# A change to a kernel

A Trainium2 kernel in raw Bass. Each change is traced through the code before it is run; then its result is given, and at the end why.

## The inputs

From the reference program:

~~~python
kernel_name = 'mk_adj_resnorm_d2_adj_r2_a6fed8'
_drawn_inputs = setup_inputs
def setup_inputs(seed: int=0):
    np.random.seed(seed)
    _w = jnp.asarray
    def _rec_inputs():
        import jax
        import jax.numpy as jnp
        _gk = jax.random.key(seed)
        x = -0.0005207 + 1.001 * jax.random.normal(jax.random.fold_in(_gk, 1), (4096, 128), jnp.float32)
        _a = jax.random.bernoulli(jax.random.fold_in(_gk, 2), 0.000976562, (4096, 4096))
        _a = jnp.logical_or(_a, jnp.swapaxes(_a, -1, -2))
        _a = jnp.logical_or(_a, jnp.eye(4096, dtype=bool))
        adj = _a.astype(jnp.int32)
        return (x, adj)
    x, adj = _rec_inputs()
    def _L0_gnn_setup():
        import jax, jax.numpy as jnp
        import numpy as np
        N = 4096
        D_IN = 128
        D_HID = 128
        D_OUT = 128
        key = jax.random.key(seed)
        k_x, k_a, k_q, k_k, k_v = jax.random.split(key, 5)
        X = jax.random.normal(k_x, (N, D_IN), dtype=jnp.float32)
        A = jax.random.randint(k_a, (N, N), 0, 2, dtype=jnp.int32)
        A = A * (1 - jnp.eye(N, dtype=jnp.int32))
        Wq = jax.random.normal(k_q, (D_IN, D_HID), dtype=jnp.float32) / 10.0
        Wk = jax.random.normal(k_k, (D_IN, D_HID), dtype=jnp.float32) / 10.0
        Wv = jax.random.normal(k_v, (D_IN, D_OUT), dtype=jnp.float32) / 10.0
        return {'X': X, 'A': A, 'Wq': Wq, 'Wk': Wk, 'Wv': Wv}
    _L0_gnn_all = _L0_gnn_setup()
    _L0_gnn_in = {k: v for k, v in _L0_gnn_all.items() if k in ('Wq', 'Wk', 'Wv')}
    del _L0_gnn_all
    def _L1_gnn_setup():
        import jax, jax.numpy as jnp
        import numpy as np
        N = 4096
        D_IN = 128
        D_OUT = 128
        NEG_INF = -9000000000000000.0
        key = jax.random.key(seed)
        k1, k2, k3, k4 = jax.random.split(key, 4)
        node_features = jax.random.normal(k1, (N, D_IN), dtype=jnp.float32)
        adjacency_matrix = jax.random.randint(k2, (N, N), 0, 2, dtype=jnp.int32)
        W = jax.random.normal(k3, (D_OUT, D_IN), dtype=jnp.float32) / np.sqrt(D_IN)
        b_W = jnp.zeros((D_OUT,), dtype=jnp.float32)
        a_vec = jax.random.normal(k4, (2 * D_OUT,), dtype=jnp.float32) / np.sqrt(2 * D_OUT)
        b_a = jnp.zeros((1,), dtype=jnp.float32)
        return {'node_features': node_features, 'adjacency_matrix': adjacency_matrix, 'W': W, 'b_W': b_W, 'a_vec': a_vec, 'b_a': b_a}
    _L1_gnn_all = _L1_gnn_setup()
    _L1_gnn_in = {k: v for k, v in _L1_gnn_all.items() if k in ('W', 'b_W', 'a_vec', 'b_a')}
    del _L1_gnn_all
    return {'x': x, 'adj': adj, 'L0_gnn_Wq': _L0_gnn_in['Wq'], 'L0_gnn_Wk': _L0_gnn_in['Wk'], 'L0_gnn_Wv': _L0_gnn_in['Wv'], 'L1_gnn_W': _L1_gnn_in['W'], 'L1_gnn_b_W': _L1_gnn_in['b_W'], 'L1_gnn_a_vec': _L1_gnn_in['a_vec'], 'L1_gnn_b_a': _L1_gnn_in['b_a']}
def setup_inputs(seed=0):
    import zlib
    import numpy as np
    out = dict(_drawn_inputs(seed))
    spreads = {'L1_gnn_b_W': (0.0, 0.1)}
    factors = {}
    for name, (base, spread) in spreads.items():
        noise = np.random.default_rng([zlib.crc32(name.encode()), seed]).standard_normal(out[name].shape)
        drawn = base * np.exp(spread * noise) if base else spread * noise
        out[name] = jnp.asarray(drawn.astype(out[name].dtype))
    for name, factor in factors.items():
        out[name] = (out[name] * factor).astype(out[name].dtype)
    return out
~~~

## The kernel

This version passes the check below. Parts that the changes do not touch are left out, as marked.

~~~python
from contextlib import ExitStack
import numpy as np
import concourse.bass as bass
from concourse import mybir
F32 = mybir.dt.float32
F16 = mybir.dt.float16
F8 = mybir.dt.float8e4
I32 = mybir.dt.int32
ALU = mybir.AluOpType
ACT = mybir.ActivationFunctionType
AX = mybir.AxisListType.X
P = 128
EPS = 1e-5
SLOPE = 0.2
MAX_EXP = 13.5
MAX_F = 1.7
V_SCALE = 1024.0
FLT_MAX = float(np.finfo(np.float32).max)
NEG = 9e15
CODE_SCALE, CODE_BIAS = 255.0, -254.0
BELOW = 1 - 2.0 ** -11
def graph_layers(nc, x, adj, Wq, Wk, Wv, W, b, a_vec, b_a, out, force_general=False):
    N, D = x.shape
    assert D == P and N == 4096
    T = N // P
    Q = 4
    QUADS = T // Q
    G = 4
    TG = T // G
    GW = TG * P
    HW = GW // 2
    U = 16
    S = G * U
    CW = 1024
    PW = 512
    CHUNKS = N // CW
    PARTS = 4
    LOADS = PARTS * CHUNKS * G
    SLOTS = 8
    NA = 3
    NE = 8
    CODES_AHEAD = 4
    EXPS_AT = (1, 2, 3, 4, 6, 8)
    HALVED = 3
    FIRST = QUADS - 4
    W2_AT, W2_KEPT_AT = (5, 8), (8, 11)
    SPREAD_AT, R_AT = (11, 13), (12, 14)
    ACC_AT, PROJECT_AT, FIN_AT, SQUARE_AT, VARY_AT = 4, 5, 8, 10, 12
    NEXT_HALF = 3
    U_READY, CENTRE_READY, BB_READY, M0_READY, CS_READY = 3, 5, 7, 8, 9
    DEN_READY, ROWS_READY, W2_READY = 10, 12, 13
    DIAG_AT = 40
# ... lines 53 to 62 left out
    with ExitStack() as ctx:
        def sb(name, shape, dt=F32):
            return ctx.enter_context(nc.sbuf_tensor(name, shape, dt))
        def sem(name):
            return ctx.enter_context(nc.semaphore(name))
        banks = ctx.enter_context(nc.psum_tensor("banks", [P, 8, 512], F32))
        bank = [banks[:, i, :] for i in range(8)]
        def wide(i):
            return banks[:, i:i + 2, :].rearrange("p b c -> p (b c)")
        def quad(i):
            return banks[:, i:i + 2, :].rearrange("p b (h c) -> p (b h) c", h=2)
        ps_acc = [[bank[0], bank[1]], [bank[2], bank[3]]]
        ps_y0 = [quad(0), quad(2)] + [quad(2)] * (QUADS - 2)
        ps_xt = [bank[7], bank[4], bank[6]] + [bank[7]] * (QUADS - 3)
        ps_at = [bank[4 + i][:, :].bitcast(F16) for i in range(NA)]
        ps_code = [bank[4 + i][:, :].bitcast(F8).rearrange("p (n b) -> p n b", b=2) for i in range(NA)]
        ps_row = bank[7]
        ps_row2 = bank[6]
        ps_exp = [bank[4 + i][:, 256:256 + 2 * Q].rearrange("p (k q) -> p k q", k=2) for i in range(2)]
        ps_u = bank[5]
        ps_m0 = bank[6]
        ps_cs = bank[3]
        ps_w2 = bank[7]
        ident = sb("ident", [P, P])
        ident16 = sb("ident16", [P, P], F16)
        ones = sb("ones", [P, P])
# ... lines 89 to 104 left out
        e_half = e_sb[:, :, :].rearrange("p k n -> p (k n)").bitcast(F16).rearrange(
            "p (k n h) -> p k n h", k=NE, h=2)
# ... lines 107 to 112 left out
        R = sb("R", [P, 2, GW])
        x_tr = sb("x_tr", [P, 4, Q * P])
        acc_t = sb("acc_t", [P, GW])
# ... lines 116 to 182 left out
        r_ready = sem("r_ready")
# ... lines 184 to 189 left out
        mm_done = sem("mm_done")
        acc_copied = sem("acc_copied")
        half_done = sem("half_done")
        fin_mm = sem("fin_mm")
        rden_ready = sem("rden_ready")
        y_ready = sem("y_ready")
# ... lines 196 to 205 left out
        def wait_xhat(eng, i):
            if i < 2:
                eng.wait_ge(xhat_ready, i + 1)
            else:
                eng.wait_ge(xhat_later, i - 1)
        def group_at(slot, offset):
            g, rest = divmod(slot - offset, U)
            return g - 1 if rest == 0 and 1 <= g < G else None
        def quad_tiles(i):
            return slice(Q * i, Q * (i + 1))
        QW = Q * P
# ... lines 217 to 246 left out
        KEPT = [4 * QUADS, 7 * QUADS]
        SCORED = [16, 10]
        VARIED = [25, 19]
        ROWS = [26, 20]
        def if_general(eng):
            eng.wait_ge(verdict, 14)
            return eng.If(eng.value_load(flag[0:1, 0:1]) != 0)
        def tensor_general(pe):
            made = [0]
            def product(ins):
                made[0] += 1
                ins.then_inc(g_made, 1)
                pe.wait_ge(g_kept, made[0])
            def turned(src):
                for i in range(QUADS):
                    for q in range(Q):
                        ins = nc.tensor.transpose(bank[0][:, q * P:(q + 1) * P], src[:, Q * i + q, :],
                                                  ident[:, :])
                    product(ins)
            def by_rows(w):
                for i in range(QUADS):
                    product(nc.tensor.matmul(bank[0][:, :], w[:, :], xhat_t[:, i * QW:(i + 1) * QW],
                                             start=True, stop=True))
            def by_cols(w, bias_row):
                for i in range(QUADS):
                    for q in range(Q):
                        t = Q * i + q
                        dst = bank[0][:, q * P:(q + 1) * P]
                        ins = nc.tensor.matmul(dst, xhat_t[:, t * P:(t + 1) * P], w[:, :], start=True,
                                               stop=bias_row is None)
                        if bias_row is not None:
                            ins = nc.tensor.matmul(dst, ones[0:1, :], bias_row[:, :], start=False, stop=True)
                    product(ins)
# ... lines 280 to 318 left out
                def keep(dst):
                    kept[0] += 1
                    act.wait_ge(g_made, kept[0])
                    nc.scalar.copy(dst, bank[0][:, :]).then_inc(g_kept, 1)
                def keep_all(dst):
                    for i in range(QUADS):
                        keep(dst(i))
                def cols(buf):
                    return lambda i: buf[:, i * QW:(i + 1) * QW]
                def by_tile(buf):
                    return lambda i: buf[:, Q * i:Q * (i + 1), :].rearrange("p q d -> p (q d)")
# ... lines 330 to 352 left out
        def sync_general(sp):
            with if_general(sp):
                for q in range(2):
                    sp.wait_ge(stored[q], 16 * G)
                sp.dma_start(wq, Wq).then_inc(g_loaded, 16)
                sp.dma_start(wk, Wk).then_inc(g_loaded, 16)
                sp.dma_start(x_sb[:, :, :], x_nat).then_inc(g_loaded, 16)
                sp.dma_start(w_t, W.rearrange("o d -> d o"), allow_slow_non_contiguous=True).then_inc(g_loaded, 16)
                sp.wait_ge(g_loaded, 64)
            for q in range(2):
                sp.wait_ge(stored[q], 16 * G)
        def gpsimd_general(pool):
            with if_general(pool):
                for n in range(2):
                    with pool.Fori(0, T) as t:
                        pool.wait_ge(g_vec[n], ROWS[n] * t + VARIED[n])
                        nc.gpsimd.tensor_tensor(frstd[:, 0, 0:1], frv[:, 0:1], minus_half[:, :],
                                                ALU.pow).then_inc(g_rstd[n], 1)
        def vector_general(dve):
            with if_general(dve):
# ... lines 373 to 376 left out
                        def step(ins):
                            done[0] += 1
                            ins.then_inc(g_vec[n], 1)
                            dve.wait_ge(g_vec[n], ROWS[n] * t + done[0])
# ... lines 381 to 430 left out
                nc.vector.tensor_scalar(s_col[:, :], bank[1][:, 0:T], cs[:, 0:1], None,
                                        ALU.add).then_inc(g_small, 1)
                dve.wait_ge(g_small, 2)
                tiles(1)
        with nc.Block() as block:
            @block.sync
            def _(sp):
                def load_x(i):
                    sp.dma_start(x_sb[:, quad_tiles(i), :], x_t[:, i, :, :]).then_inc(x_loaded[i], 16)
                def load(m):
                    n, part = divmod(m, PARTS)
                    g, c = divmod(n, CHUNKS)
                    k, h = divmod(part, 2)
                    col = c * CW + k * PW
                    if m >= SLOTS:
                        sp.wait_ge(codes_ready, m - SLOTS + 1)
                    sp.dma_start(a_parts[:, m % SLOTS, :, :],
                                 adj_t[:, 2 * g + h, :, col:col + PW]).then_inc(a_loaded[m % SLOTS], 16)
                def store(g, q):
                    if 2 * g + q < 2 * G - 1:
                        sp.wait_ge(out_ready, 2 * g + q + 1)
                    else:
                        sp.wait_ge(out_scaled, 2)
                    sp.dma_start(out_t[:, 2 * g + q, :, :], out_sb[:, quad_tiles(q), :]).then_inc(stored[q], 16)
                load_x(0)
                sp.dma_start(acol[:, :], a_cols, allow_slow_non_contiguous=True).then_inc(avec_loaded, 16)
                load_x(1)
                load(0)
                load_x(2)
                load(1)
                load_x(3)
                load(2)
                load(3)
                for i in range(4, QUADS):
# ... lines 465 to 479 left out
            def _(pool):
# ... lines 481 to 499 left out
                def biases():
                    pool.wait_ge(norm_ready, 1)
                    nc.gpsimd.tensor_scalar(bias[:, 2:3], norm_u[:, :], D ** 0.5, cs[:, 0:1],
                                            ALU.mult, ALU.add).then_inc(bias_ready, 1)
                    nc.gpsimd.tensor_scalar(bias[:, 0:1], norm_u[:, :], (1 - SLOPE) * D ** 0.5, None,
                                            ALU.mult).then_inc(bias_ready, 1)
                    nc.gpsimd.tensor_scalar(bias[:, 1:2], norm_u[:, :], -0.5 * D ** 0.5, float(np.log(V_SCALE)),
                                            ALU.mult, ALU.add).then_inc(bias_ready, 1)
                    pool.wait_ge(bias_ready, 1)
                    nc.gpsimd.tensor_scalar(bias[:, 3:4], bias[:, 2:3], 1 - SLOPE, None,
                                            ALU.mult).then_inc(bias_ready, 1)
                def root(i):
                    if i >= 2:
                        wait_xhat(pool, i - 2)
                        pool.wait_ge(aggr_ready, i - 1)
                        pool.wait_ge(rstd_ready, i - 1)
                        nc.gpsimd.tensor_scalar(rv[:, i % 2, :], mean_var[:, i % 2, :, 1], EPS, None,
                                                ALU.add).then_inc(rv_ready, 1)
                    pool.wait_ge(rv_ready, i + 1)
                    nc.gpsimd.tensor_tensor(rstd[:, i % 2, :], rv[:, i % 2, :],
                                            minus_half[:, :].broadcast_to([P, Q]), ALU.pow).then_inc(rstd_ready, 1)
                def divide(i):
                    pool.wait_ge(rstd_ready, i + 1)
                    nc.gpsimd.tensor_tensor(xhat_st[:, quad_tiles(i), :], xhat_st[:, quad_tiles(i), :],
                                            rstd[:, i % 2, :].unsqueeze(2).broadcast_to([P, Q, D + 2]),
                                            ALU.mult).then_inc(xhat_later, 1)
                def words(i):
                    ts = quad_tiles(i)
                    pool.wait_ge(exps_ready, 3 * i + 3)
                    nc.gpsimd.tensor_scalar(cr_half[:, :, ts, 1], cr_exp[:, :, ts], BELOW, None,
                                            ALU.mult).then_inc(words_ready, 1)
                    pool.wait_ge(words_ready, 2 * i + 1)
                    nc.gpsimd.tensor_tensor(cr_half[:, :, ts, 0], cr_exp[:, :, ts], cr_half[:, :, ts, 1],
                                            ALU.subtract).then_inc(words_ready, 1)
                def features(i, half=None):
                    ts, rs = quad_tiles(i), slice(0, Q)
                    made, kept = feat_ready, parts_ready
                    if half is not None:
                        ts, rs = slice(Q // 2 * half, Q // 2 * (half + 1)), slice(Q // 2 * half, Q // 2 * (half + 1))
                    if half == 0:
                        made, kept = feat_half, parts_half
                    f = feat[:, i % 2, rs, :]
                    n = rs.stop - rs.start
                    pool.wait_ge(exps_ready, 3 * i + 1)
                    wait_xhat(pool, i)
                    if i >= 2:
                        pool.wait_ge(parts_ready, 2 * (i - 1))
                    nc.gpsimd.tensor_tensor(f[:, :, 0:D - 1], xhat[:, ts, 0:D - 1],
                                            v_exp[:, ts].unsqueeze(2).broadcast_to([P, n, D - 1]),
                                            ALU.mult).then_inc(made, 1)
                    nc.gpsimd.tensor_copy(f[:, :, D - 1], v_exp[:, ts]).then_inc(made, 1)
                    pool.wait_ge(made, 2 * i + 2)
                    nc.gpsimd.tensor_copy(fh[:, ts, :], f).then_inc(kept, 1)
                    pool.wait_ge(kept, 2 * i + 1)
                    nc.gpsimd.tensor_tensor(fl[:, ts, :], f, fh[:, ts, :], ALU.subtract).then_inc(kept, 1)
# ... lines 555 to 568 left out
                        pool.wait_ge(stored[q], 16 * g)
                    nc.gpsimd.tensor_tensor(out_sb[:, quad_tiles(q), :], y[:, quad_tiles(q), :],
                                            frstd[:, q, :].unsqueeze(2).broadcast_to([P, Q, D]),
                                            ALU.mult).then_inc(out_ready, 1)
                biases()
                root(0)
                root(1)
                features(0, 0)
                features(0, 1)
                features(1)
                for i in (2, 3):
                    root(i)
                    divide(i)
                words(2)
# ... lines 583 to 603 left out
            def _(act):
# ... lines 605 to 608 left out
                act.dma_start(brow[:, :], b_row).then_inc(biases_loaded, 16)
                def copy_xt(i):
                    act.wait_ge(xt_ready, i + 1)
                    if i >= 4:
                        act.wait_ge(y0_ready, i - 3)
                    nc.scalar.copy(x_tr[:, i % 4, :], ps_xt[i][:, :]).then_inc(xt_copied, 1)
                def keep(i):
                    act.wait_ge(y0_ready, i + 1)
                    nc.scalar.copy(xhat_st[:, quad_tiles(i), :], ps_y0[i][:, :, 0:D + 2]).then_inc(y0_kept, 1)
                def exps(i):
                    ts = quad_tiles(i)
                    if i < 2:
                        act.wait_ge(cols_ready, i + 1)
                        act.wait_ge(bias_ready, 4)
                        act.wait_ge(at_half, i + 1)
                        exp_c, exp_r = ps_exp[i][:, 0, :], ps_exp[i][:, 1, :]
                    else:
                        wait_xhat(act, i)
                        exp_c, exp_r = cr_exp[:, 0, ts], cr_exp[:, 1, ts]
                    nc.scalar.activation(v_exp[:, ts], st_cols[:, ts, 1], ACT.Exp, bias=bias[:, 1:2],
                                         scale=1.0).then_inc(exps_ready, 1)
                    nc.scalar.activation(exp_r, st_cols[:, ts, 0], ACT.Exp, bias=bias[:, 3:4],
                                         scale=1 - SLOPE).then_inc(exps_ready, 1)
                    nc.scalar.activation(exp_c, st_cols[:, ts, 1], ACT.Exp, bias=bias[:, 0:1],
                                         scale=SLOPE - 1).then_inc(exps_ready, 1)
                def rows(g, h, src):
                    act.wait_ge(row_ready, 2 * g + h + 1)
                    if g >= 2:
                        act.wait_ge(p_ready, 2 * U * (g - 1))
                    nc.scalar.copy(R[:, g % 2, h * HW:(h + 1) * HW], src[:, :]).then_inc(r_ready, 1)
                def codes(m):
                    n, part = divmod(m, PARTS)
                    k, h = divmod(part, 2)
                    act.wait_ge(a_loaded[m % SLOTS], 16 * (m // SLOTS + 1))
                    if n >= 2:
                        act.wait_ge(at_ready, 4 * (n - 2) + 2 * (k + 1))
                    nc.scalar.activation(a8[:, n % 2, Q * h:Q * (h + 1), k * PW:(k + 1) * PW],
                                         a_parts[:, m % SLOTS, :, :],
                                         ACT.Relu, bias=code_bias[:, :], scale=CODE_SCALE,
                                         saturate=False).then_inc(codes_ready, 1)
                def copy_acc(g, h):
                    act.wait_ge(mm_done, 2 * U * (g + 1))
                    if g >= 1:
                        act.wait_ge(fin_mm, 2 * g)
                    nc.scalar.copy(acc_t[:, h * HW:(h + 1) * HW], ps_acc[g % 2][h][:, :]).then_inc(acc_copied, 1)
                def squares(g, q):
                    act.wait_ge(y_ready, 2 * g + q + 1)
                    if g >= 1:
                        act.wait_ge(frv_ready, 2 * g + q - 1)
                    for r in range(Q):
                        ins = nc.scalar.activation(junk[:, q, r, :], y[:, Q * q + r, :], ACT.Square,
                                                   accum_out=ss[:, q, r:r + 1])
                    ins.then_inc(ss_ready, 1)
                copy_xt(0)
                copy_xt(1)
                act.wait_ge(consts_ready, 12)
                codes(0)
                exps(0)
                exps(1)
                rows(0, 0, ps_row)
                copy_xt(2)
                codes(1)
                rows(0, 1, ps_row2)
                copy_xt(3)
# ... lines 673 to 691 left out
                        if (g := group_at(slot, SQUARE_AT + NEXT_HALF * q)) is not None:
                            squares(g, q)
                g = G - 1
                act.wait_ge(fin_mm, 2 * g)
                act.wait_ge(half_done, 1)
                nc.scalar.copy(acc_t[:, 0:HW], ps_acc[g % 2][0][:, :]).then_inc(acc_copied, 1)
                squares(g, 0)
                act.wait_ge(half_done, 2)
                for k in range(2):
                    cols = slice(k * HW // 2, (k + 1) * HW // 2)
                    nc.scalar.copy(acc_t[:, HW:GW][:, cols], ps_acc[g % 2][1][:, cols]).then_inc(acc_copied, 1)
                act.wait_ge(frv_ready, 2 * g)
                for r in range(2):
                    act.wait_ge(y_last, r + 1)
                    nc.scalar.activation(junk[:, 1, r, :], y[:, Q + r, :], ACT.Square,
                                         accum_out=ss[:, 1, r:r + 1]).then_inc(ss_ready, 1)
                act.wait_ge(frstd_ready, 2 * G)
                act.wait_ge(stored[1], 16 * g)
# ... lines 710 to 715 left out
            def _(dve):
                done = [0]
                def step(ins, s=vec_const):
                    done[0] += 1
                    ins.then_inc(s, 1)
                    dve.wait_ge(s, done[0])
# ... lines 722 to 727 left out
                dve.wait_ge(pe_const, 2)
                nc.vector.tensor_tensor(m0_t[:, :], ps_m0[:, 0:D], ident[:, :], ALU.add).then_inc(vec_const, 1)
                dve.wait_ge(pe_const, 3)
                nc.vector.tensor_copy(centre_u[:, D:D + 2], ps_u[:, 2:4]).then_inc(vec_const, 1)
# ... lines 732 to 734 left out
                nc.vector.scalar_tensor_tensor(out=bb[:, 0:1], in0=acol[:, 0:1], scalar=acol[:, 1:2], in1=bcol[:, :],
                                               op0=ALU.add, op1=ALU.mult).then_inc(vec_const, 1)
                nc.vector.tensor_tensor(bb[:, 1:2], u[:, 1:2], u[:, 1:2], ALU.mult).then_inc(vec_const, 1)
                done[0] += 2
# ... lines 739 to 747 left out
                def weights2(n):
                    dve.wait_ge(pe_const, 6 + n)
                    if n == 0:
                        step(nc.vector.tensor_copy(w_tc[:, :], ps_w2[:, 0:D]))
                        step(nc.vector.tensor_copy(brow_c[:, :], ps_w2[0:1, D:2 * D]))
                        assert done[0] == ROWS_READY
                    else:
                        step(nc.vector.tensor_copy(w2c_den[:, 0:D], ps_w2[:, 0:D]))
                        assert done[0] == W2_READY
# ... lines 757 to 790 left out
                def divide(i, cols):
                    ins = nc.vector.tensor_tensor(xhat_st[:, quad_tiles(i), cols], ps_y0[i][:, :, cols],
                                                  rstd[:, i % 2, :].unsqueeze(2).broadcast_to(
                                                      [P, Q, cols.stop - cols.start]), ALU.mult)
                    if cols.start == D:
                        ins.then_inc(cols_ready, 1)
                    else:
                        ins.then_inc(xhat_ready, 1)
                def words(i):
                    ts = quad_tiles(i)
                    dve.wait_ge(exps_ready, 3 * i + 3)
                    nc.vector.tensor_scalar(cr_half[:, :, ts, 1], ps_exp[i], BELOW, None,
                                            ALU.mult).then_inc(words_ready, 1)
                    dve.wait_ge(words_ready, 2 * i + 1)
                    nc.vector.tensor_tensor(cr_half[:, :, ts, 0], ps_exp[i], cr_half[:, :, ts, 1],
                                            ALU.subtract).then_inc(words_ready, 1)
                def edges(s, b):
                    g, t = divmod(s, U)
                    k = 2 * s + b
                    if b == 0:
                        dve.wait_ge(at_ready, s + 1)
                        if t == 0:
                            dve.wait_ge(r_ready, 2 * (g + 1))
                        if g == 0 and t % 2 == 0:
                            dve.wait_ge(words_ready, t + 2)
                    if k >= NE:
                        dve.wait_ge(mm_done, k - NE + 1)
                    nc.vector.scalar_tensor_tensor(out=e_sb[:, k % NE, :], in0=R[:, g % 2, :],
                                                   scalar=cr_word[:, 0, 2 * t + b:2 * t + b + 1],
                                                   in1=ps_code[s % NA][:, :, b], op0=ALU.max,
                                                   op1=ALU.mult).then_inc(p_ready, 1)
                def half_edges(s, b, h):
                    k = 2 * s + b
                    if b == 0:
                        dve.wait_ge(at_half if h == 0 else at_ready, s + 1)
                    dve.wait_ge(r_ready, h + 1)
                    cols = slice(h * HW, (h + 1) * HW)
                    nc.vector.scalar_tensor_tensor(out=e_sb[:, k, cols], in0=R[:, 0, cols], scalar=cr_word[:, 0, k:k + 1],
                                                   in1=ps_code[s][:, cols, b], op0=ALU.max,
                                                   op1=ALU.mult).then_inc(p_half if h == 0 else p_ready, 1)
                def divisors(g, q, ps):
                    dve.wait_ge(fin_mm, 2 * g + q + 1)
                    nc.vector.reciprocal(rden[:, q, :], ps[:, :, D]).then_inc(rden_ready, 1)
                def residuals(g, q, ps, rs):
                    n = 2 * g + q
                    if rs[0] == 0:
                        dve.wait_ge(rden_ready, n + 1)
                        if g >= 1:
                            dve.wait_ge(out_ready, n - 1)
                    for r in rs:
                        ins = nc.vector.scalar_tensor_tensor(out=y[:, Q * q + r, :], in0=ps[:, r, 0:D],
                                                             scalar=rden[:, q, r:r + 1],
                                                             in1=xhat[:, Q * n + r, :], op0=ALU.mult, op1=ALU.add)
                    if rs[-1] == Q - 1:
                        ins.then_inc(y_ready, 1)
                def variances(g, q):
                    n = 2 * g + q
                    dve.wait_ge(ss_ready, n + 1)
                    nc.vector.tensor_scalar(frv[:, Q * n:Q * (n + 1)], ss[:, q, :], 1.0 / D, EPS, ALU.mult,
                                            ALU.add).then_inc(frv_ready, 1)
                scores, inner = slice(D, D + 2), slice(0, D)
                stats(0)
                stats(1)
                dve.wait_ge(rstd_ready, 1)
                divide(0, scores)
                divide(0, inner)
                dve.wait_ge(rstd_ready, 2)
                divide(1, scores)
                words(0)
                words(1)
                half_edges(0, 0, 0)
                half_edges(0, 1, 0)
                divide(1, inner)
                half_edges(1, 0, 0)
                half_edges(1, 1, 0)
# ... lines 866 to 898 left out
                nc.vector.scalar_tensor_tensor(out=ext[:, 0:1], in0=norm_u[:, :], scalar=D ** 0.5, in1=ext[:, 0:1],
                                               op0=ALU.mult, op1=ALU.subtract).then_inc(verdict, 1)
                nc.vector.tensor_tensor(ext[:, 1:2], ext[:, 1:2], bias[:, 2:3], ALU.add).then_inc(verdict, 1)
                nc.vector.scalar_tensor_tensor(out=ext[:, 2:3], in0=norm_u[:, :], scalar=-0.5 * D ** 0.5,
                                               in1=ext[:, 2:3], op0=ALU.mult, op1=ALU.add).then_inc(verdict, 1)
                nc.vector.tensor_scalar(checks[:, T + 3:T + 4], ext[:, 3:4], 1.0, None, ALU.is_ge).then_inc(verdict, 1)
                dve.wait_ge(verdict, 8)
# ... lines 906 to 911 left out
                ps = quad(4)
                for k in range(2):
                    dve.wait_ge(fin_mm, 2 * g + 2 + k)
                    nc.vector.reciprocal(rden[:, 1, 2 * k:2 * k + 2], ps[:, 2 * k:2 * k + 2, D]).then_inc(rden_ready, 1)
                    dve.wait_ge(rden_ready, 2 * g + 2 + k)
                    dve.wait_ge(out_ready, 2 * g)
                    for r in (2 * k, 2 * k + 1):
                        nc.vector.scalar_tensor_tensor(out=y[:, Q + r, :], in0=ps[:, r, 0:D], scalar=rden[:, 1, r:r + 1],
                                                       in1=xhat[:, T - Q + r, :], op0=ALU.mult,
                                                       op1=ALU.add).then_inc(y_last, 1)
                for r in (2, 3):
                    dve.wait_ge(y_last, r + 1)
                    ins = nc.vector.bn_stats(bn[:, r, :], y[:, Q + r, :])
                ins.then_inc(bn_ready, 1)
                dve.wait_ge(ss_ready, 2 * G + 1)
                nc.vector.tensor_scalar(frv[:, T - Q:T - 2], ss[:, 1, 0:2], 1.0 / D, EPS, ALU.mult,
                                        ALU.add).then_inc(frv_last, 1)
                dve.wait_ge(bn_ready, QUADS + 1)
                nc.vector.scalar_tensor_tensor(out=moments[:, 0, 2:4], in0=bn[:, 2:4, 2], scalar=D * EPS,
                                               in1=bn[:, 2:4, 5], op0=ALU.add, op1=ALU.add).then_inc(moments_ready, 1)
                nc.vector.scalar_tensor_tensor(out=moments[:, 1, 2:4], in0=bn[:, 2:4, 1], scalar=-1.0,
                                               in1=bn[:, 2:4, 4], op0=ALU.mult, op1=ALU.mult).then_inc(moments_ready, 1)
                dve.wait_ge(moments_ready, 2 * 2 + 2)
                nc.vector.scalar_tensor_tensor(out=frv[:, T - 2:T], in0=moments[:, 0, 2:4], scalar=1.0 / D,
                                               in1=moments[:, 1, 2:4], op0=ALU.mult, op1=ALU.add).then_inc(frv_last, 1)
                dve.wait_ge(frv_last, 2)
                nc.vector.tensor_scalar(checks[:, 0:T], frv[:, :], FLT_MAX, None, ALU.is_le).then_inc(verdict, 1)
# ... lines 939 to 947 left out
                if force_general:
                    total += 1.0
                nc.vector.tensor_scalar(flag[:, :], ps_row[0:1, 0:1], total, None, ALU.not_equal).then_inc(verdict, 1)
                vector_general(dve)
            @block.tensor
            def _(pe):
                pe.wait_ge(consts_ready, 11)
                def x_turned(i):
                    pe.wait_ge(x_loaded[i], 16)
                    if i == 3:
                        pe.wait_ge(r_ready, 1)
                    elif i >= 4:
                        pe.wait_ge(xt_copied, i)
                    for q in range(Q):
                        ins = nc.tensor.transpose(ps_xt[i][:, q * P:(q + 1) * P], x_sb[:, Q * i + q, :], ident[:, :])
                    ins.then_inc(xt_ready, 1)
                def layer0(i):
                    pe.wait_ge(xt_copied, i + 1)
                    if i == 0:
                        pe.wait_ge(vec_const, M0_READY)
                    elif i == 1:
                        pe.wait_ge(vec_const, CS_READY)
                    elif i == 2:
                        pe.wait_ge(xhat_ready, 2)
                    elif i > 2:
                        pe.wait_ge(y0_kept, i - 2)
                    for q in range(Q):
                        ins = nc.tensor.matmul(ps_y0[i][:, q, 0:D + 2], x_tr[:, i % 4, q * P:(q + 1) * P],
                                               m0c_um[:, :], start=True, stop=True)
                    ins.then_inc(y0_ready, 1)
# ... lines 978 to 990 left out
                def weights(n):
                    if n == 0:
                        pe.wait_ge(avec_loaded, 16)
                        pe.wait_ge(w_loaded, 16)
                        nc.tensor.matmul(ps_u[:, 0:2], w_nat[:, :], acol[:, :], start=True,
                                         stop=True).then_inc(pe_const, 1)
                        pe.wait_ge(wv_loaded, 16)
                        nc.tensor.transpose(ps_m0[:, 0:D], wv[:, :], ident[:, :]).then_inc(pe_const, 1)
                        pe.wait_ge(vec_const, U_READY)
                        nc.tensor.matmul(ps_u[:, 2:4], centre, u[:, :], start=True, stop=True).then_inc(pe_const, 1)
                    else:
                        pe.wait_ge(vec_const, CENTRE_READY)
                        nc.tensor.matmul(ps_m0[:, 0:D + 2], m0_t[:, :], centre_u[:, :], start=True,
                                         stop=True).then_inc(pe_const, 1)
                        pe.wait_ge(vec_const, BB_READY)
                        pe.wait_ge(biases_loaded, 16 * 2)
                        nc.tensor.matmul(ps_cs[:, 0:2], ones[:, :], bb[:, :], start=True, stop=False,
                                         skip_group_check=True)
                        nc.tensor.matmul(ps_cs[:, 0:1], ones[0:1, :], ba[:, :], start=False, stop=True,
                                         skip_group_check=True).then_inc(pe_const, 1)
                def weights2(n):
                    if n == 0:
                        pe.wait_ge(xt_copied, QUADS)
                        nc.tensor.matmul(ps_w2[:, 0:D], w_nat[:, :], centre, start=True, stop=True)
                        nc.tensor.matmul(ps_w2[0:1, D:2 * D], bcol[:, :], centre, start=True,
                                         stop=True).then_inc(pe_const, 1)
                    else:
                        pe.wait_ge(vec_const, ROWS_READY)
                        nc.tensor.matmul(ps_w2[:, 0:D], less_last[:, :], w_tc[:, :], start=True, stop=False)
                        nc.tensor.matmul(ps_w2[:, 0:D], e_last[:, :], brow_c[:, :], start=False,
                                         stop=True).then_inc(pe_const, 1)
                def turn(s):
                    n, c = divmod(s, 4)
                    if c % 2 == 0:
                        pe.wait_ge(codes_ready, PARTS * n + c + 2)
                    if s == 2:
                        pe.wait_ge(r_ready, 2)
                    if s >= NA:
                        pe.wait_ge(p_ready, 2 * (s - NA + 1))
                    for r in range(TG):
                        ins = nc.tensor.transpose(ps_at[s % NA][:, r * P:(r + 1) * P],
                                                  a16[:, n % 2, r, c // 2, :, c % 2], ident16[:, :])
                    ins.then_inc(at_ready, 1)
                def half_turn(s, h):
                    pe.wait_ge(codes_ready, h + 1)
                    for r in range(Q * h, Q * (h + 1)):
                        ins = nc.tensor.transpose(ps_at[s][:, r * P:(r + 1) * P], a16[:, 0, r, 0, :, s], ident16[:, :])
                    ins.then_inc(at_half if h == 0 else at_ready, 1)
                def half_sums(s, h):
                    if h == 0:
                        if s == 0:
                            pe.wait_ge(xhat_ready, 1)
                            pe.wait_ge(parts_half, 2)
                        else:
                            pe.wait_ge(parts_ready, 2)
                    for b in range(2):
                        pe.wait_ge(p_half if h == 0 else p_ready, 2 * s + b + 1)
                        ins = products(s, b, h)
                        if h == 1:
                            ins.then_inc(mm_done, 1)
                def sums(s):
                    g, t = divmod(s, U)
                    if t == 0:
                        if g == 1:
                            pe.wait_ge(y0_kept, QUADS - 2)
                        else:
                            pe.wait_ge(y_ready, 2 * (g - 1))
                    if g == 0 and t % 2 == 0:
                        pe.wait_ge(parts_ready, 2 * (t // 2 + 1))
                    for b in range(2):
                        pe.wait_ge(p_ready, 2 * s + b + 1)
                        products(s, b, 0)
                        products(s, b, 1).then_inc(mm_done, 1)
                def products(s, b, h):
                    g, t = divmod(s, U)
                    k, j = 2 * s + b, 2 * t + b
                    cols = slice(h * HW, (h + 1) * HW)
                    for n, (f, part) in enumerate(((fl, 1), (fh, 1), (fh, 0))):
                        ins = nc.tensor.matmul(ps_acc[g % 2][h][:, :], f[:, j, :], e_half[:, k % NE, cols, part],
                                               start=(j == 0 and n == 0), stop=(j == T - 1 and n == 2))
                    return ins
                def project(g, q, ps):
                    pe.wait_ge(acc_copied, 2 * g + q + 1)
                    if q == 0:
                        pe.wait_ge(acc_copied, 2 * g + 2)
                    else:
                        pe.wait_ge(y_ready, 2 * g + 1)
                    projections(q, ps, range(Q)).then_inc(fin_mm, 1)
                def projections(q, ps, rs):
                    for r in rs:
                        c = (Q * q + r) * P
                        ins = nc.tensor.matmul(ps[:, r, 0:D + 1], acc_t[:, c:c + P], w2c_den[:, :], start=True,
                                               stop=True)
                    return ins
                def last_sums():
                    units = range(S - HALVED, S)
                    for s in units:
                        for b in range(2):
                            pe.wait_ge(p_ready, 2 * s + b + 1)
                            ins = products(s, b, 0)
                    ins.then_inc(half_done, 1)
                    for s in units:
                        for b in range(2):
                            ins = products(s, b, 1)
                        if s == S - HALVED:
                            pe.wait_ge(acc_copied, 2 * G - 1)
                            pe.wait_ge(y_ready, 2 * G - 2)
                            projections(0, quad(0), range(Q)).then_inc(fin_mm, 1)
                    ins.then_inc(half_done, 1)
                    for k in range(2):
                        pe.wait_ge(acc_copied, 2 * G + k)
                        projections(1, quad(4), range(2 * k, 2 * k + 2)).then_inc(fin_mm, 1)
                def keep_busy(ps, n):
                    for _ in range(n):
                        nc.tensor.matmul(ps[:, 0:P], ident16[:, :], ident16[:, :], start=True, stop=True)
                pe.wait_ge(vec_const, 1)
                keep_busy(bank[0], 8)
                x_turned(0)
                weights(0)
                x_turned(1)
                weights(1)
                keep_busy(bank[0], 4)
                layer0(0)
                layer0(1)
                half_turn(0, 0)
                half_turn(1, 0)
                x_turned(2)
                keep_busy(ps_row, 8)
                spread(0, 0, ps_row)
# ... lines 1120 to 1136 left out
                for slot in range(2, S):
                    if slot in W2_AT:
                        weights2(W2_AT.index(slot))
                    for h in range(2):
                        if slot % U == SPREAD_AT[h] and slot // U + 1 < G:
                            spread(slot // U + 1, h, ps_row)
                    for q in range(2):
                        if (g := group_at(slot, PROJECT_AT + NEXT_HALF * q)) is not None:
                            project(g, q, quad(2 * (g % 2)))
                    if FIRST < slot < S - NA:
                        turn(slot + NA)
                    if slot < S - HALVED:
                        sums(slot)
                    if slot + 3 < QUADS:
                        layer0(slot + 3)
                    if slot + 4 < QUADS:
                        x_turned(slot + 4)
                    if slot <= FIRST:
                        turn(slot + 2)
                    if slot == FIRST:
                        turn(slot + 3)
                last_sums()
                before = nc.cur_bb
                pe.br("pe_tail")
                nc.switch_bb("pe_general", parent=before)
                tensor_general(pe)
# ... lines 1163 to 1170 left out
_INS = ['x', 'adj', 'L0_gnn_Wq', 'L0_gnn_Wk', 'L0_gnn_Wv', 'L1_gnn_W', 'L1_gnn_b_W', 'L1_gnn_a_vec', 'L1_gnn_b_a']
def kernel(**inputs):
# ... lines 1173 to 1178 left out
    for name in _INS:
        a = _np.ascontiguousarray(inputs[name])
        arrays[f"in_{name}_dram"] = a
        args.append(nc.dram_tensor(f"in_{name}_dram", a.shape, _mybir.dt.from_np(a.dtype), kind="ExternalInput").ap())
    out = nc.dram_tensor("out_0_dram", inputs["x"].shape, _mybir.dt.float32, kind="ExternalOutput").ap()
# ... lines 1184 to 1187 left out
~~~

## The check

Each version is built for the chip and then run in the instruction-level simulator with its race detector on. The run must end, and the outputs must be finite and agree with the reference within bounds. A version can fail by a data race, a semaphore race, a deadlock, NaN or inf, wrong values, a read of memory that it has not written, or a refusal by the build. The simulator fills memory that was never written with NaN and refuses most reads of bytes that still belong to an earlier tile.

## Change 1, to the kernel above

~~~diff
--- before.py
+++ after.py
@@ -29,6 +29,7 @@
     TG = T // G
     GW = TG * P
     HW = GW // 2
+    LAST = GW - 2 * P
     U = 16
     S = G * U
     CW = 1024
@@ -42,7 +43,7 @@
     CODES_AHEAD = 4
     EXPS_AT = (1, 2, 3, 4, 6, 8)
     HALVED = 3
-    FIRST = QUADS - 4
+    LATE = QUADS + 1
     W2_AT, W2_KEPT_AT = (5, 8), (8, 11)
     SPREAD_AT, R_AT = (11, 13), (12, 14)
     ACC_AT, PROJECT_AT, FIN_AT, SQUARE_AT, VARY_AT = 4, 5, 8, 10, 12
@@ -79,6 +80,7 @@
         ps_row = bank[7]
         ps_row2 = bank[6]
         ps_exp = [bank[4 + i][:, 256:256 + 2 * Q].rearrange("p (k q) -> p k q", k=2) for i in range(2)]
+        ps_last = ps_row[:, 0:2 * P]
         ps_u = bank[5]
         ps_m0 = bank[6]
         ps_cs = bank[3]
@@ -454,8 +456,8 @@
                     sp.dma_start(out_t[:, 2 * g + q, :, :], out_sb[:, quad_tiles(q), :]).then_inc(stored[q], 16)
                 load_x(0)
                 sp.dma_start(acol[:, :], a_cols, allow_slow_non_contiguous=True).then_inc(avec_loaded, 16)
+                load(0)
                 load_x(1)
-                load(0)
                 load_x(2)
                 load(1)
                 load_x(3)
@@ -572,8 +574,8 @@
                                             ALU.mult).then_inc(out_ready, 1)
                 biases()
                 root(0)
+                features(0, 0)
                 root(1)
-                features(0, 0)
                 features(0, 1)
                 features(1)
                 for i in (2, 3):
@@ -660,9 +662,9 @@
                                                    accum_out=ss[:, q, r:r + 1])
                     ins.then_inc(ss_ready, 1)
                 copy_xt(0)
-                copy_xt(1)
                 act.wait_ge(consts_ready, 12)
                 codes(0)
+                copy_xt(1)
                 exps(0)
                 exps(1)
                 rows(0, 0, ps_row)
@@ -695,11 +697,9 @@
                 act.wait_ge(fin_mm, 2 * g)
                 act.wait_ge(half_done, 1)
                 nc.scalar.copy(acc_t[:, 0:HW], ps_acc[g % 2][0][:, :]).then_inc(acc_copied, 1)
+                act.wait_ge(half_done, 2)
+                nc.scalar.copy(acc_t[:, HW:GW], ps_acc[g % 2][1][:, :]).then_inc(acc_copied, 1)
                 squares(g, 0)
-                act.wait_ge(half_done, 2)
-                for k in range(2):
-                    cols = slice(k * HW // 2, (k + 1) * HW // 2)
-                    nc.scalar.copy(acc_t[:, HW:GW][:, cols], ps_acc[g % 2][1][:, cols]).then_inc(acc_copied, 1)
                 act.wait_ge(frv_ready, 2 * g)
                 for r in range(2):
                     act.wait_ge(y_last, r + 1)
@@ -854,9 +854,9 @@
                 dve.wait_ge(rstd_ready, 1)
                 divide(0, scores)
                 divide(0, inner)
+                words(0)
                 dve.wait_ge(rstd_ready, 2)
                 divide(1, scores)
-                words(0)
                 words(1)
                 half_edges(0, 0, 0)
                 half_edges(0, 1, 0)
@@ -915,6 +915,11 @@
                     nc.vector.reciprocal(rden[:, 1, 2 * k:2 * k + 2], ps[:, 2 * k:2 * k + 2, D]).then_inc(rden_ready, 1)
                     dve.wait_ge(rden_ready, 2 * g + 2 + k)
                     dve.wait_ge(out_ready, 2 * g)
+                    if k == 0:
+                        dve.wait_ge(half_done, 3)
+                        dve.wait_ge(acc_copied, 2 * G)
+                        nc.vector.tensor_tensor(acc_t[:, LAST:GW], ps_last[:, :], acc_t[:, LAST:GW],
+                                                ALU.add).then_inc(acc_copied, 1)
                     for r in (2 * k, 2 * k + 1):
                         nc.vector.scalar_tensor_tensor(out=y[:, Q + r, :], in0=ps[:, r, 0:D], scalar=rden[:, 1, r:r + 1],
                                                        in1=xhat[:, T - Q + r, :], op0=ALU.mult,
@@ -1045,7 +1050,7 @@
                             pe.wait_ge(parts_ready, 2)
                     for b in range(2):
                         pe.wait_ge(p_half if h == 0 else p_ready, 2 * s + b + 1)
-                        ins = products(s, b, h)
+                        ins = products(s, b, halves[h])
                         if h == 1:
                             ins.then_inc(mm_done, 1)
                 def sums(s):
@@ -1059,15 +1064,18 @@
                         pe.wait_ge(parts_ready, 2 * (t // 2 + 1))
                     for b in range(2):
                         pe.wait_ge(p_ready, 2 * s + b + 1)
-                        products(s, b, 0)
-                        products(s, b, 1).then_inc(mm_done, 1)
-                def products(s, b, h):
+                        products(s, b, halves[0])
+                        products(s, b, halves[1]).then_inc(mm_done, 1)
+                def products(s, b, cols):
                     g, t = divmod(s, U)
                     k, j = 2 * s + b, 2 * t + b
-                    cols = slice(h * HW, (h + 1) * HW)
+                    h, first = divmod(cols.start, HW)
+                    dst, opened = ps_acc[g % 2][h][:, first:first + cols.stop - cols.start], j == 0
+                    if cols.start == LAST:
+                        dst, opened = ps_last[:, :], k == 2 * (S - HALVED)
                     for n, (f, part) in enumerate(((fl, 1), (fh, 1), (fh, 0))):
-                        ins = nc.tensor.matmul(ps_acc[g % 2][h][:, :], f[:, j, :], e_half[:, k % NE, cols, part],
-                                               start=(j == 0 and n == 0), stop=(j == T - 1 and n == 2))
+                        ins = nc.tensor.matmul(dst, f[:, j, :], e_half[:, k % NE, cols, part],
+                                               start=(opened and n == 0), stop=(j == T - 1 and n == 2))
                     return ins
                 def project(g, q, ps):
                     pe.wait_ge(acc_copied, 2 * g + q + 1)
@@ -1076,6 +1084,7 @@
                     else:
                         pe.wait_ge(y_ready, 2 * g + 1)
                     projections(q, ps, range(Q)).then_inc(fin_mm, 1)
+                halves = slice(0, HW), slice(HW, GW)
                 def projections(q, ps, rs):
                     for r in rs:
                         c = (Q * q + r) * P
@@ -1087,19 +1096,24 @@
                     for s in units:
                         for b in range(2):
                             pe.wait_ge(p_ready, 2 * s + b + 1)
-                            ins = products(s, b, 0)
+                            ins = products(s, b, slice(0, HW))
                     ins.then_inc(half_done, 1)
-                    for s in units:
-                        for b in range(2):
-                            ins = products(s, b, 1)
-                        if s == S - HALVED:
-                            pe.wait_ge(acc_copied, 2 * G - 1)
-                            pe.wait_ge(y_ready, 2 * G - 2)
-                            projections(0, quad(0), range(Q)).then_inc(fin_mm, 1)
-                    ins.then_inc(half_done, 1)
+                    pe.wait_ge(r_ready, 2 * G)
                     for k in range(2):
-                        pe.wait_ge(acc_copied, 2 * G + k)
-                        projections(1, quad(4), range(2 * k, 2 * k + 2)).then_inc(fin_mm, 1)
+                        for s in units:
+                            if s == S - 1:
+                                if k == 0:
+                                    pe.wait_ge(acc_copied, 2 * G - 1)
+                                    pe.wait_ge(y_ready, 2 * G - 2)
+                                    projections(0, quad(0), range(Q)).then_inc(fin_mm, 1)
+                                else:
+                                    pe.wait_ge(acc_copied, 2 * G)
+                                    projections(1, quad(4), range(2)).then_inc(fin_mm, 1)
+                            for b in range(2):
+                                ins = products(s, b, (slice(HW, LAST), slice(LAST, GW))[k])
+                        ins.then_inc(half_done, 1)
+                    pe.wait_ge(acc_copied, 2 * G + 1)
+                    projections(1, quad(4), range(2, 4)).then_inc(fin_mm, 1)
                 def keep_busy(ps, n):
                     for _ in range(n):
                         nc.tensor.matmul(ps[:, 0:P], ident16[:, :], ident16[:, :], start=True, stop=True)
@@ -1107,10 +1121,9 @@
                 keep_busy(bank[0], 8)
                 x_turned(0)
                 weights(0)
+                weights(1)
+                layer0(0)
                 x_turned(1)
-                weights(1)
-                keep_busy(bank[0], 4)
-                layer0(0)
                 layer0(1)
                 half_turn(0, 0)
                 half_turn(1, 0)
@@ -1143,7 +1156,7 @@
                     for q in range(2):
                         if (g := group_at(slot, PROJECT_AT + NEXT_HALF * q)) is not None:
                             project(g, q, quad(2 * (g % 2)))
-                    if FIRST < slot < S - NA:
+                    if LATE < slot < S - NA:
                         turn(slot + NA)
                     if slot < S - HALVED:
                         sums(slot)
@@ -1151,9 +1164,9 @@
                         layer0(slot + 3)
                     if slot + 4 < QUADS:
                         x_turned(slot + 4)
-                    if slot <= FIRST:
+                    if slot <= LATE:
                         turn(slot + 2)
-                    if slot == FIRST:
+                    if slot == LATE:
                         turn(slot + 3)
                 last_sums()
                 before = nc.cur_bb
~~~

### Trace

1. The diff, in order.
 - `LAST = GW - 2 * P` = 768. `FIRST` (4) is replaced by `LATE = QUADS + 1` = 9.
 - `ps_last` names bank 7, columns 0:256.
 - Sync: `load(0)` goes before `load_x(1)`. Pool: `features(0, 0)` goes before `root(1)`. ACT: `codes(0)` goes before `copy_xt(1)`.
 - ACT tail: one copy of the second half, before `squares(g, 0)`.
 - DVE: `words(0)` goes before the wait for `rstd_ready` 2. The tail adds `ps_last` into `acc_t[:, 768:1024]`.
 - PE: `products` takes a column slice. `last_sums` splits the second half into bank 3 columns 0:256 and bank 7 columns 0:256.
 - PE start: `weights(1)` and `layer0(0)` go before `x_turned(1)`, and four busy matmuls go.
 - PE loop: `turn(slot + 2)` is kept through slot 9.

2. Does the startup order lock? PE runs `x_turned(0)`, `weights(0)`, `weights(1)`, `layer0(0)`. `layer0(0)` needs `xt_copied` 1, which ACT's `copy_xt(0)` gives, and `vec_const` 8, fed by `pe_const` from the weights. ACT then does `codes(0)`, which waits for `a_loaded[0]` 16, a load with no wait because m=0 is below `SLOTS`. `copy_xt(1)` gets `xt_ready` 2 from `x_turned(1)`. `layer0(1)` needs `xt_copied` 2 and `vec_const` 9, and `half_turn(0, 0)` follows with `codes_ready` 1. No cycle is visible.

3. Pool and DVE: `features(0, 0)` waits for `exps_ready` 1 and `xhat_ready` 1. `exps(0)` waits for `cols_ready` 1, `bias_ready` 4 and `at_half` 1, none of which needs `root(1)`. DVE gives `cols_ready` 1 and `xhat_ready` 1 through both `divide(0, ...)` calls before `words(0)`. `words(0)` waits for `exps_ready` 3, all from `exps(0)`. Pool then reaches `root(1)`, DVE gets `rstd_ready` 2, `divide(1, scores)` gives `cols_ready` 2, and `exps(1)` runs. The counts of `words_ready` still run 1, 2 then 3, 4. Closed on the printed lines; the body of `stats` is left out.

4. Bank users at the start: `x_turned(1)` writes bank 4, and `half_turn(0, 0)` writes bank 4 after `layer0(1)` has waited for `xt_copied` 2. `words(0)` reads bank 4 after `exps_ready` 3, while PE may be in bank 5. `x_turned(2)` writes bank 6, whose `m0` reader is covered by `vec_const` 9. The later half-turn waits lie in lines left out.

5. Turns: slot 4 now issues `turn(6)` only, slot 5 `turn(7)`, slot 9 `turn(11)` and `turn(12)`, slot 10 `turn(13)`, slot 60 `turn(63)`. Every s is made once, in order. Could `sums(slot)` starve? `sums(8)` needs `p_ready` 18, hence `turn(8)`, issued in slot 6. `turn(10)` in slot 8 waits for `p_ready` 16, edges of unit 7, the last reader of bank 5. `weights2(1)` in slot 8 needs `vec_const` 12 from DVE, with turns through 9 already issued. The DVE loop is left out; at slots 2 to 4 this same lag already existed, so an edge offset that breaks it would have to be new. Nothing printed shows one.

6. End counts, g=3. Units are 61, 62, 63; k = 122..127, `e_sb` slots 2..7, none rewritten. The first pass waits for `p_ready` up to 128, then `half_done` 1. Pass k=0 does units 61 and 62, waits for `acc_copied` 7 and `y_ready` 6, projects (`fin_mm` 7), does unit 63, then `half_done` 2. ACT copies bank 3 (`acc_copied` 8). Pass k=1 does units 61 and 62 in bank 7, waits for `acc_copied` 8, projects r=0,1 (`fin_mm` 8), does unit 63, then `half_done` 3. DVE waits for `fin_mm` 8, `half_done` 3, `acc_copied` 8, adds, and makes `acc_copied` 9. PE then projects r=2,3 (`fin_mm` 9). No cycle. The two incrementers of `acc_copied` are ordered by the DVE wait for 8.

7. Memory at the end: the r=0,1 projection reads `acc_t` 512:768, the DVE add writes 768:1024, and r=2,3 read it after 9. `squares(3, 0)` needs `y_ready` 7, which needs `fin_mm` 7 and no later `fin_mm` count. Banks 4 and 5 are free of code readers once `p_ready` is 128. Bank 7's last spread has been copied by `r_ready` 8, which `pe.wait_ge(r_ready, 2 * G)` demands. ACT reads bank 3 while PE writes banks 7 and 4. The DVE add has one PSUM input, `ps_last`, and an SBUF output in fp32; legal.

8. Arithmetic: for `slice(HW, LAST)`, `divmod(512, 512)` gives h=1, first=0, so dst is bank 3 columns 0:256. For `slice(LAST, GW)` the destination is replaced by bank 7, opened at k=122, n=0. Bank 3 columns 256:512 hold units 48..60, bank 7 holds 61..63, and their sum is whole. The `has_written` bits are right: the bank 7 start clears only bank 7, as the Trainium skill's PSUM page describes the zero region. Hardware values come out correct.

9. Are the accumulation groups well formed for a checker? Bank 3 is opened with `start` over 512 columns at j=0. Every matmul through unit 60 has `stop=False`. The one with `stop=(j == T - 1 and n == 2)` now covers columns 0:256 only. Columns 256:512 of bank 3 are never named by a `stop`, and ACT then reads `ps_acc[g % 2][1][:, :]`, all 512. On silicon `last_mm` has no effect, and the PSUM page says a synchronised mid-group read is allowed. The tool, however, has its own check: the code passes `skip_group_check=True` in exactly one printed shape, `ps_cs[:, 0:2]` started and `ps_cs[:, 0:1]` stopped.

10. Could the flag there serve another purpose? That pair also mixes contraction sizes 128 and 1. `weights2(1)` continues a group over the same columns without the flag, though the shape of `e_last` is left out. The distinctive feature of `ps_cs` is a continuation narrower than its start, followed by reading the unstopped column. The new bank 3 sequence repeats both features, and its `nc.tensor.matmul(dst, ...)` carries no flag. The exact rule of the check is not printed; the Trainium skill does not say. This stays a strong but inferred fault.

11. The name `halves` is assigned after the functions that use it but before any of them is called. `keep_busy` removal drops no semaphore.

12. Weighing: semaphores, banks and sums close on the printed lines. The riskiest access for data is the new use of bank 7, closed by the wait for `r_ready` 8 and the DVE wait for `half_done` 3. What remains is the accumulation group in bank 3 that is continued and stopped over half its columns, then read whole, without the flag used for the like case. The forecast is a refusal by the group check, with real doubt about how strict that check is.

Verdict before the run: the build refuses it (chance of passing: 46 in 100).

### Result

The version passed the check. It also gave the right result on a Trainium2 chip.

## Why change 1 passed

A near version failed with a data race:

~~~text
PsumBankConflict: PSUM bank conflict (core 0): Activation READ(banks) and the earlier PE WRITE(banks) both use PSUM bank 3, partitions 0-31, and nothing orders them: the earlier instruction is PE instruction #1443 and engine Activation is only synchronized with PE instructions through #1440.
Prior Instruction I-3707 :  PE Matmult out=[dt.float32@banks_set+1792:[[4096, 128], [1, 256]]] in=[dt.float16@e_sb_set+5632:[[16384, 128], [2, 256]], dt.float16@f_parts_set+3328:[[8192, 128], [1, 128]]] start_tensor_calc=False stop_tensor_calc=False tile_size=(128, 128) tile_position=(0, 0) 
[cut]
~~~

From that version to this one (the hunks that bear on the fault; one other is left out):

~~~diff
--- before.py
+++ after.py
@@ -81,4 +81,5 @@
         ps_row2 = bank[6]
         ps_exp = [bank[4 + i][:, 256:256 + 2 * Q].rearrange("p (k q) -> p k q", k=2) for i in range(2)]
+        ps_last = ps_row[:, 0:2 * P]
         ps_u = bank[5]
         ps_m0 = bank[6]
@@ -697,10 +698,7 @@
                 act.wait_ge(half_done, 1)
                 nc.scalar.copy(acc_t[:, 0:HW], ps_acc[g % 2][0][:, :]).then_inc(acc_copied, 1)
-                for k in range(2):
-                    act.wait_ge(half_done, 2 + k)
-                    cols = slice(k * QW4, (k + 1) * QW4)
-                    nc.scalar.copy(acc_t[:, HW:GW][:, cols], ps_acc[g % 2][1][:, cols]).then_inc(acc_copied, 1)
-                    if k == 0:
-                        squares(g, 0)
+                act.wait_ge(half_done, 2)
+                nc.scalar.copy(acc_t[:, HW:GW], ps_acc[g % 2][1][:, :]).then_inc(acc_copied, 1)
+                squares(g, 0)
                 act.wait_ge(frv_ready, 2 * g)
                 for r in range(2):
@@ -918,4 +916,9 @@
                     dve.wait_ge(rden_ready, 2 * g + 2 + k)
                     dve.wait_ge(out_ready, 2 * g)
+                    if k == 0:
+                        dve.wait_ge(half_done, 3)
+                        dve.wait_ge(acc_copied, 2 * G)
+                        nc.vector.tensor_tensor(acc_t[:, LAST:GW], ps_last[:, :], acc_t[:, LAST:GW],
+                                                ALU.add).then_inc(acc_copied, 1)
                     for r in (2 * k, 2 * k + 1):
                         nc.vector.scalar_tensor_tensor(out=y[:, Q + r, :], in0=ps[:, r, 0:D], scalar=rden[:, 1, r:r + 1],
@@ -1068,9 +1071,10 @@
                     k, j = 2 * s + b, 2 * t + b
                     h, first = divmod(cols.start, HW)
-                    to = slice(first, first + cols.stop - cols.start)
+                    dst, opened = ps_acc[g % 2][h][:, first:first + cols.stop - cols.start], j == 0
+                    if cols.start == LAST:
+                        dst, opened = ps_last[:, :], k == 2 * (S - HALVED)
                     for n, (f, part) in enumerate(((fl, 1), (fh, 1), (fh, 0))):
-                        ins = nc.tensor.matmul(ps_acc[g % 2][h][:, to], f[:, j, :], e_half[:, k % NE, cols, part],
-                                               start=(j == 0 and n == 0), stop=(j == T - 1 and n == 2),
-                                               skip_group_check=cols.stop - cols.start < HW)
+                        ins = nc.tensor.matmul(dst, f[:, j, :], e_half[:, k % NE, cols, part],
+                                               start=(opened and n == 0), stop=(j == T - 1 and n == 2))
                     return ins
                 def project(g, q, ps):
@@ -1095,4 +1099,5 @@
                             ins = products(s, b, slice(0, HW))
                     ins.then_inc(half_done, 1)
+                    pe.wait_ge(r_ready, 2 * G)
                     for k in range(2):
                         for s in units:
@@ -1106,5 +1111,5 @@
                                     projections(1, quad(4), range(2)).then_inc(fin_mm, 1)
                             for b in range(2):
-                                ins = products(s, b, slice(HW + k * QW4, HW + (k + 1) * QW4))
+                                ins = products(s, b, (slice(HW, LAST), slice(LAST, GW))[k])
                         ins.then_inc(half_done, 1)
                     pe.wait_ge(acc_copied, 2 * G + 1)
~~~

The tightest place is the end of the last group. ACT copies all of bank 3 while PE still has products to make for the last 256 columns.

In the near version both k passes of PE wrote bank 3, and ACT copied the first 256 columns after `half_done` 2. The message names a PE write at `banks_set+1792`. Since 1792 = 3 × 512 + 256, that is bank 3, columns 256:512, unordered with an ACT read of bank 3. The columns were disjoint but the bank was the same. The deciding rule is in the message and in the Trainium skill's PSUM page: accesses are guarded by bank and quadrant, not by address.

Here `dst, opened = ps_last[:, :], k == 2 * (S - HALVED)` sends the k=1 products of units 61 to 63 to bank 7. The last write to bank 3 therefore precedes `half_done` 2, for which ACT waits before its single full copy. `pe.wait_ge(r_ready, 2 * G)` (8) orders bank 7 after ACT's last row copy. DVE waits for `half_done` 3 and `acc_copied` 8 before adding, and PE waits for 9 before projecting r=2,3.

The chip result for this version was right. The near version on a chip is not run, but the skill page describes such a collision as a hardware error there.

The trace in hindsight. Steps 9, 10 and 12 went wrong. They took the stop over columns 0:256, followed by the read `ps_acc[g % 2][1][:, :]`, as a likely refusal because `ps_cs` carries `skip_group_check=True`. One use of an opt-out flag shows only that its author set it, not that the builder refuses a narrower stop. The pass without the flag shows no refusal for this shape.

Step 9 already held what is true on silicon: the stop flag has no effect there, and a synchronised mid-group read is allowed. The printed code supplies the synchronisation through `half_done` 2. Step 10 also claimed that the unstopped `ps_cs` column is read afterwards, but no printed line shows that read, so this support was assumed.

Steps 6 to 8 recount correctly: k = 122..127, `e_sb` slots 2..7, `fin_mm` 7, 8, 9 and `acc_copied` 8, 9. One sentence of step 7 is false in part: it has PE writing bank 4 while ACT reads bank 3, but the projection into bank 4 waits for `acc_copied` 8, which that ACT copy itself gives. Only the bank 7 products can overlap the read, and step 7 did not name this separation of banks 3 and 7 as what decides the case. The passing version has no second fault.

To carry over. When the tail of a PSUM accumulation is split so that one part can be copied early, check that the remaining matmuls write a different bank (or at least a different quadrant), that the new bank's earlier reader is waited for, and that the partial sums are joined. Do not infer a refusal from a skip flag used elsewhere.
